# A change to a kernel

A Trainium2 kernel in raw Bass. Each change is traced through the code before it is run; then its result is given, and at the end why.

## The inputs

From the reference program:

~~~python
kernel_name = 'mk_gnn_resnorm_d4_gnn_r64_f388a5'
~~~

The reference program's inputs, by name, type and shape:

~~~text
x: float32 [50000, 256]
src: int32 [12500]
dst: int32 [12500]
edge_attr_64: float32 [12500, 64]
L0_gnn_W1: float32 [256, 8, 32]
L0_gnn_a_src1: float32 [8, 32]
L0_gnn_a_dst1: float32 [8, 32]
L0_gnn_b1: float32 [256]
L0_gnn_W2: float32 [256, 1, 256]
L0_gnn_a_src2: float32 [1, 256]
L0_gnn_a_dst2: float32 [1, 256]
L0_gnn_b2: float32 [256]
L1_gnn_Wq: float32 [256, 256]
L1_gnn_bq: float32 [256]
L1_gnn_Wk: float32 [256, 256]
L1_gnn_bk: float32 [256]
L1_gnn_Wv: float32 [256, 256]
L1_gnn_bv: float32 [256]
L2_gnn_W1: float32 [320, 256]
L2_gnn_b1: float32 [256]
L2_gnn_W2: float32 [256, 256]
L2_gnn_b2: float32 [256]
L2_gnn_Wg: float32 [320, 256]
L2_gnn_bg: float32 [256]
L2_gnn_gamma: float32 [256]
L2_gnn_beta: float32 [256]
L3_gnn_W_in: float32 [256, 256]
L3_gnn_b_in: float32 [256]
L3_gnn_W_out: float32 [256, 256]
L3_gnn_b_out: float32 [256]
~~~

## The kernel

This version passes the check below. Parts that the changes do not touch are left out, as marked.

~~~python
import itertools
from contextlib import ExitStack, contextmanager
import numpy as np
import concourse.bass as bass
from concourse import mybir
P = 128
F32 = mybir.dt.float32
I32 = mybir.dt.int32
ALU = mybir.AluOpType
ACT = mybir.ActivationFunctionType
AXX = mybir.AxisListType.X
BIG = 1e30
# ... lines 13 to 15 left out
class Stage:
    count = 0
    def __init__(self, nc):
        self.nc, self.sems, self.ctx = nc, [], ExitStack()
        Stage.count += 1
        self.tag = f"s{Stage.count}_"
    def __enter__(self):
        return self
    def sb(self, name, shape, dt=F32, n=None):
        if n is None:
            return self.ctx.enter_context(self.nc.sbuf_tensor(self.tag + name, shape, dt))
        return [self.ctx.enter_context(self.nc.sbuf_tensor(f"{self.tag}{name}{i}", shape, dt)) for i in range(n)]
    def ps(self, name, n):
        return [self.ctx.enter_context(self.nc.psum_tensor(f"{self.tag}{name}{i}", [P, 512], F32)) for i in range(n)]
    def sem(self, name, n=None):
        got = [self.nc.alloc_semaphore(self.tag + (name if n is None else f"{name}{i}")) for i in range(n or 1)]
        self.sems += got
        return got[0] if n is None else got
# ... lines 34 to 38 left out
def upto(sems, u, j, back=0, inc=1):
    n = len(sems)
    assert back <= n
    return sems[(u - back) % n], (j + 1 if u >= back else j + 0) * inc
class Chain:
    def __init__(self, eng, sem, per=None, turn=0):
        self.eng, self.sem, self.per = eng, sem, per
        self.base, self.k = (0 if per is None else turn * per), 0
# ... lines 47 to 49 left out
    def wait(self):
        self.eng.wait_ge(self.sem, self.base + self.k)
    def close(self):
        assert self.k == self.per, (self.k, self.per)
def heads(ap, h):
    return ap.rearrange("p (h j) -> p h j", h=h)
def col(ap, t):
    return ap[:, bass.ds(t, 1)]
def tile_of(tab, t):
    return tab[bass.ds(t, 1)].rearrange("o p d -> (o p) d")
class Net:
    def __init__(self, nc, a, ctx, edge_ctx):
        self.nc, self.a = nc, a
        self.N, self.D = a["x"].shape
        self.T = T = a["key_rows"].shape[0]
        self.R = R = T * P
        self.H, self.DE = 8, a["edge_attr_t"].shape[0]
        D, H = self.D, self.H
        self.C = C = D // P
        assert T % 4 == 0 and T <= P and C == 2 and self.N < OFF_TABLE
        dram = lambda name, shape, dt=F32: nc.dram_tensor(name, shape, dt).ap()
        self.proj_dst = dram("proj_dst", [T, P, D])
        self.out1 = dram("out1", [2 * R, D])
        self.x1 = dram("x1", [2 * R, D])
        self.x2 = dram("x2", [2 * R, D])
        self.msg = dram("msg", [T, P, D])
# ... lines 76 to 78 left out
        self.eq_tab = dram("eq_tab", [T, P, P])
        self.ends = dram("ends", [T, 2, D])
        self.rep = dram("rep", [self.N, 1], I32)
        sb = lambda name, shape, dt=F32: ctx.enter_context(nc.sbuf_tensor(name, shape, dt))
# ... lines 83 to 90 left out
        self.ident = sb("ident", [P, P])
        self.ones = sb("ones", [P, P])
        self.neg_half = sb("neg_half", [P, 8])
        self.index = sb("index", [P, T, 4], I32)
        self.upper = sb("upper", [T, T])
        self.table_row = sb("table_row", [P, T], I32)
        self.inv_deg = sb("inv_deg", [P, T])
        self.bound_row = sb("bound_row", [T, 1], I32)
        self.first_row = sb("first_row", [T, 1], I32)
        self.bound_node = sb("bound_node", [T, 1], I32)
# ... lines 101 to 108 stand in the diff
        self.w_m1 = sb("w_m1", [P, C, D])
        self.w_m1e = sb("w_m1e", [self.DE, D])
        self.w_g = sb("w_g", [P, C, D])
        self.w_ge = sb("w_ge", [self.DE + 1, D])
        self.w_m2 = sb("w_m2", [P, C, D])
        self.att2 = sb("att2", [P, 2, D])
        self.row_names = ["b_in"]
        self.rows1 = sb("rows1", [1, 1, D])
        self.key_in = sb("key_in", [P, T])
# ... lines 118 to 125 left out
        self.pen_last = sb("pen_last", [T, P])
        self.is_rep = sb("is_rep", [T, P])
        self.pos = sb("pos", [P, T])
# ... lines 129 to 144 stand in the diff
        self.diag = st.sb("seg_diag", [T, 2, H, T])
        self.ends = st.sb("seg_ends", [T, 2, H])
        self.cross = st.sb("seg_cross", [T, 2, H])
        self.ask = st.sem("seg_ask")
        self.got = st.sem("seg_got")
        self.bank = st.ps("seg_bank", 4)
        self.asked = 0
        self.given = 0
    def cross_pe(self, pe, n, is_max):
        T, net, nc, bank = self.T, self.net, self.net.nc, self.bank
# ... lines 155 to 172 left out
        T, net, nc, m = self.T, self.net, self.net.nc, n * P
        V = nc.vector
# ... lines 175 to 194 left out
    def max_dve(self, ch, tot, val, n):
        T, net, nc, m = self.T, self.net, self.net.nc, n * P
        V = nc.vector
# ... lines 198 to 210 left out
        half = (n + 1) // 2
# ... lines 212 to 226 left out
def setup(net):
    nc, a, T, D, H, C, N, R = net.nc, net.a, net.T, net.D, net.H, net.C, net.N, net.R
    with Stage(nc) as st:
# ... lines 230 to 237 left out
        prod = st.sb("prod", [P, D])
# ... lines 239 to 259 left out
        v_ready = st.sem("v_ready")
        v_used = st.sem("v_used")
# ... lines 262 to 268 stand in the diff
        loads = [
            (net.index[:, :, 0:2], a["index_cols"]), (key_in_i[:], a["key_in_cols"]), (key_int[:], a["key_rows"]),
            (net.w1x[:, :, 0:D], chunks(a["w1"])), (net.w1s[:, :, 0:D], chunks(a["w1"])), (net.w2[:], chunks(a["w2"])),
# ... lines 272 to 281 left out
        def _(sp):
            with nc.allow_non_contiguous_dma("three biases as columns, once"):
                for dst, src in loads:
                    sp.dma_start(dst, src).then_inc(loaded, 16)
# ... lines 286 to 334 left out
        def _(act):
            act.wait_ge(transposed, 1)
            for m in range(C):
                mv = nc.scalar.activation(w1t[:, m, :], bank[m][:, 0:D], ACT.Copy)
            mv.then_inc(w1t_ready, 1)
            act.wait_ge(transposed, 2)
            for c in range(C):
                mv = nc.scalar.activation(net.w12[:, c, :], bank[2 + c][:, 0:D], ACT.Copy)
            mv.then_inc(w12_ready, 1)
        @block.vector
        def _(dve):
# ... lines 346 to 379 left out
            for k in range(2):
                ch.wait()
                for c in range(C):
                    ch(V.tensor_copy(rep_col[:, c * P:(c + 1) * P], att_col[:, k, c:c + 1].broadcast_to([P, P])))
                ch.wait()
                dve.sem_inc(v_ready, 1)
# ... lines 386 to 391 stand in the diff
            ch(V.tensor_tensor(prod[:], prod[:], net.bc["b1"][:], ALU.mult))
            ch.wait()
            ch(V.tensor_reduce(net.b1_dot[:], prod[:], AXX, ALU.add))
# ... lines 395 to 454 left out
def ln_stats(net, dve, chain, j, S, ready, parts, var, slots=None):
    V = net.nc.vector
# ... lines 457 to 479 left out
    return net.nc.scalar.activation(out, x, ACT.Identity, bias=s[:, 12 + i:13 + i], scale=s[:, 20 + i:21 + i])
# ... lines 481 to 491 left out
def rows2(net, tab, t, i):
    return tab[bass.ds(t * P + i * net.R, P), :]
def keys_of(net, t):
    return net.a["key_out"][bass.ds(t, 1), :].broadcast_to([P, P])
# ... lines 496 to 498 left out
    G, POWERS, POWERED = 2, 4, 8
    def __init__(self, net, ctx, tag, units):
        nc = net.nc
        self.net, self.nc, self.D, self.C, self.N, self.tag, self.ctx = net, nc, net.D, net.C, net.N, tag, ctx
        self.rows = self.G * P
        self.units = units
        G, C, D = self.G, net.C, net.D
        self.U = self.sb("u", [P, G, D], 2)
# ... lines 507 to 510 left out
        self.S = self.sb("small", [P, 48], 2)
# ... lines 512 to 518 left out
    def sb(self, name, shape, n=None):
        if n is None:
            return self.ctx.enter_context(self.nc.sbuf_tensor(f"{self.tag}_{name}", shape, F32))
        return [self.ctx.enter_context(self.nc.sbuf_tensor(f"{self.tag}_{name}{i}", shape, F32)) for i in range(n)]
    def sem(self, name):
        return self.nc.alloc_semaphore(f"{self.tag}_{name}")
# ... lines 525 to 528 left out
    def past(eng, sem, value):
        if not isinstance(value, int) or value > 0:
            eng.wait_ge(sem, value)
    def transpose(self, pe, j, u):
        pe.wait_ge(self.x3_ready, j * 2 + (u + 1))
        self.past(pe, self.x3t_ready, j * 2 + u)
        for c in range(self.C):
            for g in range(self.G):
                mm = self.nc.tensor.transpose(self.tp[:, (2 * c + g) * P:(2 * c + g + 1) * P], self.X3[u][:, g, c * P:(c + 1) * P], self.net.ident[:])
        mm.then_inc(self.x3t_made, 1)
# ... lines 539 to 554 left out
        V, s = self.nc.vector, self.S[u]
# ... lines 556 to 559 left out
        V = self.nc.vector
        ch = Chain(dve, self.z_chain, 6, j * 2 + u)
# ... lines 562 to 570 left out
        V, s = self.nc.vector, self.S[u]
# ... lines 572 to 599 left out
        G, C, D = self.G, net.C, net.D
        self.XT = self.sb("xt", [P, C, G * P], 2)
        self.W = self.sb("w", [P, G, D], 2)
        self.HT = self.sb("ht", [P, C, G * P])
        self.xt_in = [self.sem(f"xt_loaded{u}") for u in range(2)]
        self.stored = [self.sem(f"stored{u}") for u in range(2)]
        self.ht_ready, self.out_made, self.w_made, self.w_ready, self.var5_ready, self.var5_eps, self.dev5, self.o_ready = (
            self.sem(n) for n in ("ht_ready", "out_made", "w_made", "w_ready", "var5_ready", "var5_eps", "dev5", "o_ready"))
        self.x3_free = self.w_made
    def banks(self, pr, tp, hd, op):
        self.pr, self.tp, self.hd, self.op = pr, tp, hd, op
# ... lines 611 to 614 left out
    def load(self, sp, j, u):
        self.past(sp, self.projected, j * 2 + (u - 1))
        row = self.first_row(j, u)
        sp.dma_start(self.XT[u][:], self.net.a["x_t"][:, bass.ds(row, self.rows)].rearrange("(c p) n -> p c n", p=P)).then_inc(self.xt_in[u], 16)
# ... lines 619 to 622 left out
        row = self.first_row(j, u)
# ... lines 624 to 669 left out
        V = self.nc.vector
# ... lines 671 to 674 left out
        V.tensor_tensor(self.W[u][:], self.W[u][:], self.net.bc["b_out"][:].unsqueeze(1).broadcast_to([P, self.G, self.D]), ALU.add).then_inc(self.w_ready, 1)
# ... lines 676 to 753 left out
        G, D = self.G, net.D
        self.X1 = self.sb("x1_rows", [P, G, D], 2)
        self.X2 = self.sb("x2_rows", [P, G, D], 2)
        self.H = self.sb("h_rows", [P, G, D], 2)
# ... lines 758 to 765 left out
        row = self.net.R + (2 * j + u) * self.rows
# ... lines 767 to 775 left out
        net, D = self.net, self.D
# ... lines 777 to 801 left out
        V, s = self.nc.vector, self.S[u]
# ... lines 803 to 806 left out
def project1(net):
    nc, a, D, C, T, H, R = net.nc, net.a, net.D, net.C, net.T, net.H, net.R
    NX, NH, AHEAD = 6, 4, 4
    with Stage(nc) as st:
        src = Sources(net, st.ctx)
        X = st.sb("a_x", [P, 2, D], n=NX)
        XT = st.sb("a_xt", [P, 4, P], n=2)
# ... lines 814 to 816 left out
        EQ = st.sb("a_equal", [P, P], n=NH)
        KI = st.sb("a_key_in", [P, T])
        got, k_in, hs_out, hd_out, eq_out = (st.sem(f"a_{n}", m) for n, m in (
            ("gathered", NX), ("keys_loaded", NH), ("hs_stored", NH), ("hd_stored", NH), ("equal_stored", NH)))
        tp_made, xt_ready, projected_d, projected_s, projected, hs_ready, hd_ready, eq_made, ki_ready = (st.sem(f"a_{n}") for n in (
            "transposed", "xt_ready", "projected_d", "projected_s", "projected", "hs_ready", "hd_ready", "equal_made", "key_in_ready"))
        hds, hss = (st.ps(f"a_ps_{n}", 2) for n in ("d", "s"))
        tps, prs = st.ps("a_ps", 2)
        src.banks(*st.ps("a_ps_rows", 2))
        TURNS = src.units + 5
        past = src.past
        block = st.ctx.enter_context(nc.Block())
        @block.sync
        def _(sp):
# ... lines 831 to 855 left out
            for n in range(NH):
                for done in (hs_out[n], hd_out[n], eq_out[n]):
                    sp.wait_ge(done, 16 * (T // NH))
            for u in range(2):
                for done in (src.x1_out[u], src.x2_out[u], src.h_out[u]):
                    sp.wait_ge(done, 16 * (src.units // 2))
        @block.gpsimd
        def _(gp):
            def get(t):
                if t < T:
                    past(gp, tp_made, t - NX + 1)
                    for i in range(2):
                        gather(net, X[t % NX][:, i, :], a["x"], net.index[:, t, i:i + 1]).then_inc(got[t % NX], 16)
# ... lines 869 to 879 left out
        def _(pe):
# ... lines 881 to 887 left out
            def project(t):
                if t < T:
                    hd, hs, xt = hds[t % 2], hss[t % 2], XT[t % 2]
# ... lines 891 to 901 stand in the diff
                    for c in range(C):
                        mm = nc.tensor.matmul(prs[:, t % 2 * D:(t % 2 + 1) * D], xt[:, c, :], net.w12[:, c, :], start=c == 0, stop=c == C - 1)
# ... lines 904 to 916 left out
        def _(act):
            def move_x(t):
                if t < T:
                    act.wait_ge(tp_made, t + 1)
                    past(act, projected, t - 1)
                    nc.scalar.activation(XT[t % 2][:].rearrange("p k e -> p (k e)"), tps[:, :], ACT.Copy).then_inc(xt_ready, 1)
            def move_hd(t):
                if t < T:
# ... lines 925 to 931 stand in the diff
                if v := src.at(j, u, 4):
                    src.silu_rows(act, *v)
# ... lines 934 to 946 left out
        def _(dve):
            V = nc.vector
            def move_hs(t):
                if t < T:
# ... lines 951 to 957 stand in the diff
                                        net.c12[:].unsqueeze(1).broadcast_to([P, 2, D]), ALU.add).then_inc(src.u_ready, 1)
            def equal(t):
                if t < T:
                    dve.wait_ge(k_in[t % NH], 16 * (t // NH + 1))
                    past(dve, eq_out[t % NH], 16 * (t // NH))
                    V.tensor_scalar(EQ[t % NH][:], KO[t % NH][:], KI[:, t:t + 1], None, ALU.is_equal).then_inc(eq_made, 1)
            V.tensor_copy(KI[:], net.key_in[:]).then_inc(ki_ready, 1)
# ... lines 965 to 985 left out
def softmax(net, layer):
    nc, T, H = net.nc, net.T, net.H
    n = 1 if layer == 2 else H
# ... lines 989 to 999 stand in the diff
        reps_out = st.sem("sm_reps_stored")
        srcs = [(L, h) for h in range(n)] + ([(S, h) for h in range(n)] if own else [])
        block = st.ctx.enter_context(nc.Block())
# ... lines 1003 to 1010 stand in the diff
                k_all = 2 * H if own else H
                for b in range(k_all // 4):
                    for k in range(4):
# ... lines 1014 to 1020 stand in the diff
            seg.cross_pe(pe, n, True)
            seg.cross_pe(pe, n, False)
            pe.wait_ge(w_ready, 1)
            for b in range(-(-len(srcs) // 4)):
                for i, (buf, h) in enumerate(srcs[4 * b:4 * b + 4]):
                    mm = nc.tensor.transpose(bank[b][:, i * T:(i + 1) * T], buf[:, h * P:(h + 1) * P], net.ident[0:T, 0:T])
                mm.then_inc(cols_ready, 1)
        @block.scalar
# ... lines 1029 to 1035 stand in the diff
                    dst = L if b < 2 else S
                    nc.scalar.activation(dst[:, (b % 2) * 4 * P:(b % 2 + 1) * 4 * P], bank[b][0:T, :], ACT.Copy).then_inc(rows_moved, 1)
            act.wait_ge(exp_ask, 1)
            if own:
                nc.scalar.activation(S[:, 0:m], S[:, 0:m], ACT.Exp)
            nc.scalar.activation(L[:, 0:m], L[:, 0:m], ACT.Exp).then_inc(exp_done, 1)
# ... lines 1042 to 1045 left out
        @block.vector
        def _(dve):
            V = nc.vector
# ... lines 1049 to 1057 stand in the diff
            else:
                dve.wait_ge(rows_moved, (2 * H if own else H) // 4)
            for buf in (L, S) if own else (L,):
# ... lines 1061 to 1096 left out
        if layer == 1:
            @block.gpsimd
            def _(gp):
                for t in range(T):
# ... lines 1101 to 1141 stand in the diff
    first(0)
# ... lines 1143 to 1230 stand in the diff
            ch(V.tensor_tensor(net.src_rep[:], net.src_rep[:], behind[:], ALU.subtract))
            ch.wait()
            ch(V.tensor_tensor(net.src_rep[:], net.src_rep[:], is_dst[:], ALU.mult))
            ch.wait()
# ... lines 1235 to 1240 stand in the diff
    with Stage(nc) as st:
        J = st.sb("c_junk", [P, D], n=2)
        got = st.sem("c_gathered", T // CHUNK)
        dot = st.sem("c_dot_ready")
        assert T % CHUNK == 0
        past = Unmet.past
        block = st.ctx.enter_context(nc.Block())
        @block.gpsimd
        def _(gp):
            for t in range(T):
                past(gp, dot, t - CHUNK + 1)
                gather(net, net.out1_src[:, t, :], net.out1, net.table_row[:, t:t + 1]).then_inc(got[t % CHUNK], 16)
        @block.vector
        def _(dve):
            for t in range(T):
                dve.wait_ge(got[t % CHUNK], 16 * (t // CHUNK + 1))
                past(dve, dot, t - 1)
                nc.vector.tensor_tensor_reduce(J[t % 2][:], net.out1_src[:, t, :], net.att2[:, 0, :], 1.0, 0.0, ALU.mult, ALU.add,
                                               net.dots2[:, 0, t:t + 1]).then_inc(dot, 1)
def gat2(net):
    nc, a, D, C, T, R = net.nc, net.a, net.D, net.C, net.T, net.R
    G, NB = 2, 3
    N = T // G
    with Stage(nc) as st:
        EQ = st.sb("d_equal", [P, G, P], n=NB)
        O = st.sb("d_out1", [P, G, D], n=NB)
        X = st.sb("d_x", [P, G, D], n=NB)
        A = st.sb("d_agg", [P, G, D], n=2)
        XT = st.sb("d_xt", [P, C, G * P], n=2)
        Y = st.sb("d_y", [P, G, D], n=3)
        S = st.sb("d_small", [P, 32], n=2)
        EF = st.sb("d_ends", [T, 2, D])
        eq_in, o_in, x_in = (st.sem(f"d_{n}", NB) for n in ("eq_loaded", "out1_loaded", "x_gathered"))
        ends_out, stored = (st.sem(f"d_{n}", m) for n, m in (("ends_stored", 2), ("x1_stored", 3)))
        (ends_in, scattered, cleared, weighted_ready, summed, agg_ready, b_ready, tp_made, xt_ready, projected, y_ready, chain, var, dev, shift, x1_ready) = (
            st.sem(f"d_{n}") for n in ("ends_loaded", "scattered", "x_cleared", "weighted", "summed", "agg_ready", "x_biased", "transposed", "xt_ready",
                                       "projected", "y_ready", "dve_chain", "var_ready", "dev_ready", "shift_ready", "x1_ready"))
        sums, tps, prs = (st.ps(f"d_ps_{n}", 2) for n in ("sums", "t", "p"))
        TURNS = N + 5
        past = Unmet.past
        tiles = lambda tab, k: tab[k * G * P:(k + 1) * G * P, :].rearrange("(g p) d -> p g d", p=P)
        two = lambda bank: bank[:, :].rearrange("p (g d) -> p g d", g=G)
        def rows(k):
            return (P, G) if k < N else (T, 1)
        block = st.ctx.enter_context(nc.Block())
        @block.sync
        def _(sp):
            def load(k):
                if k < N:
                    past(sp, summed, k - NB + 1)
                    sp.dma_start(EQ[k % NB][:], net.eq_tab[k * G:(k + 1) * G, :, :].rearrange("g p e -> p g e")).then_inc(eq_in[k % NB], 16)
                    past(sp, agg_ready, k - NB + 1)
                    sp.dma_start(O[k % NB][:], tiles(net.out1, k)).then_inc(o_in[k % NB], 16)
# ... lines 1294 to 1403 left out
            def weigh(k):
                if k < N:
                    dve.wait_ge(eq_in[k % NB], 16 * (k // NB + 1))
                    for g in range(G):
                        t = k * G + g
                        wt = V.tensor_scalar(EQ[k % NB][:, g, :], EQ[k % NB][:, g, :], net.scores[:, 0, t:t + 1], None, ALU.mult)
                    wt.then_inc(weighted_ready, 1)
# ... lines 1411 to 1456 left out
def project_qkv(net):
    nc, D, C, T, H = net.nc, net.D, net.C, net.T, net.H
    U, TURNS = 4, T // 4
    with Stage(nc) as st:
        X = st.sb("e_x", [P, 2, D], n=U)
        I = st.sb("e_i", [P, 2], I32, n=U)
        XT = st.sb("e_xt", [P, 4, P], n=2)
# ... lines 1464 to 1469 left out
        idx, got, tp, xt, pr, kv, qk, sc = (st.sem(f"e_{n}", U) for n in (
            "index_ready", "gathered", "transposed", "xt_ready", "projected", "kv_ready", "product_ready", "scored"))
        tps, qvs, kps = (st.ps(f"e_ps_{n}", 2) for n in ("t", "qv", "k"))
        block = st.ctx.enter_context(nc.Block())
        @block.sync
        def _(sp):
            for k, name in enumerate(("bq", "bv", "bk")):
                sp.dma_start(bias[:, k, :], net.a[name].partition_broadcast(P)).then_inc(bias_in, 16)
        @block.gpsimd
        def _(gp):
            with gp.Fori(0, TURNS) as j:
                for u in range(U):
                    hold(net, gp, *upto(tp, u, j, back=U))
                    nc.gpsimd.tensor_copy(I[u][:, 0:1], col(net.table_row, j * U + u)).then_inc(idx[u], 1)
                    nc.gpsimd.tensor_copy(I[u][:, 1:2], col(net.dst_row, j * U + u)).then_inc(idx[u], 1)
                    hold(net, gp, *upto(idx, u, j, inc=2))
                    for i in range(2):
                        gather(net, X[u][:, i, :], net.x1, I[u][:, i:i + 1]).then_inc(got[u], 16)
# ... lines 1488 to 1506 left out
            def turn(j, more):
                for u in range(U):
                    if more or u + 1 < U:
                        transposes(*following(U, j, u))
                    project(j, u)
# ... lines 1512 to 1524 left out
            def turn(j, more):
                for u in range(U):
                    if more or u + 1 < U:
                        move(*following(U, j, u))
                    keys_values(j, u)
# ... lines 1530 to 1550 left out
    nc, D, T, R, H = net.nc, net.D, net.T, net.R, net.H
    G, NB = 2, 4
    N = T // G
    with Stage(nc) as st:
        EQ = st.sb("f_equal", [P, G, P], n=NB)
        X = st.sb("f_x", [P, G, D], n=NB)
        M = st.sb("f_messages", [P, G, D], n=2)
        Y = st.sb("f_y", [P, G, D], n=4)
        S = st.sb("f_small", [P, 32], n=2)
        EF = st.sb("f_ends", [T, 2, D])
        eq_in, x_in = (st.sem(f"f_{n}", NB) for n in ("eq_loaded", "x_loaded"))
        ends_out, stored = (st.sem(f"f_{n}", m) for n, m in (("ends_stored", 2), ("x2_stored", 4)))
        ends_in, scattered, msg_ready, summed, y_ready, chain, var, dev, shift, x2_ready = (st.sem(f"f_{n}") for n in (
            "ends_loaded", "scattered", "messages_ready", "summed", "y_ready", "dve_chain", "var_ready", "dev_ready", "shift_ready", "x2_ready"))
        sums = st.ps("f_sums", 2)
        TURNS = N + 3
        past = Unmet.past
        tiles = lambda tab, k: tab[k * G * P:(k + 1) * G * P, :].rearrange("(g p) d -> p g d", p=P)
        two = lambda bank: bank[:, :].rearrange("p (g d) -> p g d", g=G)
        def rows(k):
            return (P, G) if k < N else (T, 1)
        block = st.ctx.enter_context(nc.Block())
        @block.sync
        def _(sp):
            def load(k):
                if k < N:
                    past(sp, summed, k - NB + 1)
                    sp.dma_start(EQ[k % NB][:], net.eq_tab[k * G:(k + 1) * G, :, :].rearrange("g p e -> p g e")).then_inc(eq_in[k % NB], 16)
                    past(sp, y_ready, k - NB + 1)
                    sp.dma_start(X[k % NB][:], tiles(net.x1, k)).then_inc(x_in[k % NB], 16)
# ... lines 1581 to 1628 left out
        def _(act):
            for k in range(N + 1):
                p, w = rows(k)
                act.wait_ge(shift, k + 1)
                if k < N:
                    act.wait_ge(ends_out[k % 2], 16 * (k // 2 + 1))
                for g in range(w):
                    mv = nc.scalar.activation(Y[k % 4][0:p, g, :], Y[k % 4][0:p, g, :], ACT.Identity, bias=S[k % 2][0:p, 22 + g:23 + g],
                                              scale=S[k % 2][0:p, 20 + g:21 + g])
                mv.then_inc(x2_ready, 1)
# ... lines 1639 to 1676 left out
def mlp(net):
    nc, a, D, C, T, R, DE = net.nc, net.a, net.D, net.C, net.T, net.R, net.DE
    G, NB = 2, 3
    N = T // G
    with Stage(nc) as st:
# ... lines 1682 to 1685 left out
        XT = st.sb("g_xt", [P, C, G * P], n=2)
# ... lines 1687 to 1719 left out
            def load(k):
                if k < N:
                    past(sp, gate_made, k - NB + 1)
                    sp.dma_start(A[k % NB][0:DE, :], a["edge_attr_t"][:, k * G * P:(k + 1) * G * P]).then_inc(attr_in[k % NB], 16)
                    past(sp, summed, k - NB + 1)
                    sp.dma_start(EQ[k % NB][:], net.eq_tab[k * G:(k + 1) * G, :, :].rearrange("g p e -> p g e")).then_inc(eq_in[k % NB], 16)
                    past(sp, b_ready, k - NB + 1)
                    past(sp, y_ready, k - NB + 1)
                    sp.dma_start(X2[k % NB][:], tiles(net.x2, k)).then_inc(x2_in[k % NB], 16)
# ... lines 1729 to 2029 left out
def diffuse(net):
    nc, D, T, R = net.nc, net.D, net.T, net.R
    tabs = [net.h, net.h2]
    NM, NY, AHEAD, CHUNK = 10, 5, 8, 10
# ... lines 2034 to 2138 left out
        def _(act):
            for c in range(T // CHUNK):
                act.dma_start(acc[:, c * CHUNK:(c + 1) * CHUNK, :],
                              net.h[c * CHUNK * P:(c + 1) * CHUNK * P, :].rearrange("(t p) d -> p t d", p=P)).then_inc(acc_in[c], 16)
            for c in range(4):
                rows = slice(R + c * (R // 4), R + (c + 1) * (R // 4))
                act.dma_start(net.h2[rows, :], net.h[rows, :]).then_inc(copied, 16)
            for i in range(TURNS):
                dn.turn_act(act, i // 2, i % 2)
# ... lines 2148 to 2174 left out
def output(net, tab):
# ... lines 2176 to 2178 left out
    with Stage(nc) as st:
        A = st.sb("j_a", [P, G, D], n=NB)
        X = st.sb("j_x", [P, G, D], n=NB)
        XT = st.sb("j_xt", [P, C, G * P], n=2)
# ... lines 2183 to 2196 left out
        def _(sp):
            def load(k):
                if k < U:
                    past(sp, tp_made, k - NB + 1)
                    sp.dma_start(A[k % NB][:], tiles(tab, k)).then_inc(a_in[k % NB], 16)
                    past(sp, y_ready, k - NB + 1)
                    sp.dma_start(X[k % NB][:], tiles(net.x3.rearrange("t p d -> (t p) d"), k)).then_inc(x_in[k % NB], 16)
            for k in range(U):
                load(k)
        @block.gpsimd
        def _(gp):
# ... lines 2208 to 2211 left out
            def write(k):
                if 0 <= k < U:
                    gp.wait_ge(o_ready, k + 1)
                    for g in range(G):
                        nc.gpsimd.indirect_dma_start(a["out"], bass.IndirectOffsetOnAxis(net.index[:, k * G + g, 2:3], 0), Y[k % 4][:, g, :], None,
                                                     bounds_check=N - 1, oob_is_err=False).then_inc(written[k % 4], 16)
# ... lines 2218 to 2244 left out
        def _(act):
# ... lines 2246 to 2257 left out
            def norm(k):
                if 0 <= k < U:
# ... lines 2260 to 2262 left out
                    nm.then_inc(o_ready, 1)
# ... lines 2264 to 2268 left out
        def _(dve):
            V = nc.vector
            def bias(k):
                if 0 <= k < U:
                    dve.wait_ge(x_in[k % NB], 16 * (k // NB + 1))
                    V.tensor_tensor(X[k % NB][:], X[k % NB][:], net.bc["b_out"][:].unsqueeze(1).broadcast_to([P, G, D]), ALU.add).then_inc(b_ready, 1)
            def join(k):
                if 0 <= k < U:
                    dve.wait_ge(projected, k + 1)
                    dve.wait_ge(b_ready, k + 1)
                    past(dve, written[k % 4], 16 * G * (k // 4))
                    V.tensor_tensor(Y[k % 4][:], two(prs[k % 2]), X[k % NB][:], ALU.add).then_inc(y_ready, 1)
# ... lines 2281 to 2289 left out
def build(nc, a):
    with ExitStack() as ctx:
# ... lines 2292 to 2305 stand in the diff
            mlp(net)
        tab = diffuse(net)
        output(net, tab)
def layouts(x, src, dst, edge_attr):
# ... lines 2310 to 2313 left out
    tiles = lambda v, fill: np.concatenate([v, np.full(pad, fill, v.dtype)]).reshape(T, P - 1)
    key = tiles(dst, N)
    before = np.concatenate([np.full((1, 1), -1, dst.dtype), key[:-1, -1:]])
    behind = np.concatenate([key[1:, :1], np.full((1, 1), -1, dst.dtype)])
    slot = lambda v: np.concatenate([v[:, :1], v], axis=1)
    index = np.stack([slot(tiles(src, 0)).T, slot(tiles(dst, 0)).T], axis=2)
# ... lines 2320 to 2355 left out
~~~

## The check

Each version is built for the chip and then run in the instruction-level simulator with its race detector on. The run must end, and the outputs must be finite and agree with the reference within bounds. A version can fail by a data race, a semaphore race, a deadlock, NaN or inf, wrong values, a read of memory that it has not written, or a refusal by the build. The simulator fills memory that was never written with NaN and refuses most reads of bytes that still belong to an earlier tile. The race detector takes semaphore waits and drains, with what follows from them, as order. Queue order serves between TensorE's matmuls and transposes, except in the row-tile case below; on another engine it does not order a compute instruction's write after an earlier compute instruction's read, whatever the distance. It also counts as data races, when nothing orders them, two engines on one PSUM bank and 32-partition quadrant, reads included; two matmuls from different row tiles of one tiling mode into one bank and quadrant; and two Pool instructions in which different Q7 cores both read or both write the same 16 partitions, the cores being counted from each operand's start partition. A wait on an engine's compute instruction covers its earlier compute instructions. Most reads of SBUF or PSUM bytes last written under another tensor's name are refused, padding included.

## Change 1, to the kernel above

~~~diff
--- before.py
+++ after.py
@@ -101,8 +101,8 @@
         self.real = sb("real", [P, 1])
         sb = lambda name, shape, dt=F32: edge_ctx.enter_context(nc.sbuf_tensor(name, shape, dt))
         self.bc.update({n: sb(f"{n}_bc", [P, D]) for n in self.bc_names[3:]})
-        self.w1x = sb("w1x", [P, C, D + 2 * H])
-        self.w1s = sb("w1s", [P, C, D + H])
+        self.w1x = sb("w1x", [P, C, D + 4 * H])
+        self.w1s = sb("w1s", [P, C, D + 3 * H])
         self.w2 = sb("w2", [P, C, D])
         self.w_qv = sb("w_qv", [P, C, 2 * D])
         self.w_k = sb("w_k", [P, C, D])
@@ -129,16 +129,15 @@
         self.rep_i = sb("rep_i", [P, T], I32)
         self.dst_row = sb("dst_row", [P, T], I32)
         self.src_rep = sb("src_rep", [P, T])
-        self.dots2 = sb("dots2", [P, 3, T])
+        self.dots2 = sb("dots2", [P, 5, T])
         self.b1_dot = sb("b1_dot", [P, 1])
-        self.scores = sb("scores", [P, 3 * H, T])
         self.passed = nc.alloc_semaphore("waits_passed")
 def hold(net, eng, sem, value):
     eng.wait_ge(sem, value)
     eng.sem_inc(net.passed, 1)
 class Segments:
-    def __init__(self, net, st):
-        T, H = net.T, net.H
+    def __init__(self, net, st, H):
+        T = net.T
         self.net, self.T = net, T
         self.fwd = st.sb("seg_fwd", [T, H * P])
         self.bwd = st.sb("seg_bwd", [T, H * P])
@@ -262,7 +261,7 @@
         diag_ready = st.sem("diag_ready")
         rows_ready = st.sem("rows_ready")
         cols_ready = st.sem("cols_ready")
-        seg = Segments(net, st)
+        seg = Segments(net, st, H)
         bank = st.ps("setup_bank", 4)
         block = st.ctx.enter_context(nc.Block())
         chunks = lambda ap: ap.rearrange("(c p) d -> p c d", p=P)
@@ -386,6 +385,14 @@
                 dve.wait_ge(folded, k + 2)
                 V.tensor_copy(net.att2[:, k, :], bank[1][:, 0:D]).then_inc(v_used, 1)
             dve.wait_ge(v_used, 2)
+            for c in range(C):
+                for k in range(2):
+                    ch.wait()
+                    ch(V.tensor_tensor(prod[:], net.w1s[:, c, 0:D], net.att2[:, 1 - k, :], ALU.mult))
+                    ch.wait()
+                    ch(V.tensor_reduce(net.w1s[:, c, D + (k + 1) * H:D + (k + 2) * H], heads(prod[:], H), AXX, ALU.add))
+                ch.wait()
+                ch(V.tensor_copy(net.w1x[:, c, D + 2 * H:D + 4 * H], net.w1s[:, c, D + H:D + 3 * H]))
             ch.wait()
             ch(V.tensor_tensor(prod[:], net.att2[:, 0, :], net.att2[:, 1, :], ALU.add))
             ch.wait()
@@ -891,11 +898,11 @@
                     pe.wait_ge(xt_ready, t + 1)
                     past(pe, hd_ready, t - 1)
                     for c in range(C):
-                        mm = nc.tensor.matmul(hd[:, 0:D + 2 * H], xt[:, 2 + c, :], net.w1x[:, c, 0:D + 2 * H], start=c == 0, stop=c == C - 1)
+                        mm = nc.tensor.matmul(hd[:, 0:D + 4 * H], xt[:, 2 + c, :], net.w1x[:, c, :], start=c == 0, stop=c == C - 1)
                     mm.then_inc(projected_d, 1)
                     past(pe, hs_ready, t - 1)
                     for c in range(C):
-                        mm = nc.tensor.matmul(hs[:, 0:D + H], xt[:, c, :], net.w1s[:, c, :], start=c == 0, stop=c == C - 1)
+                        mm = nc.tensor.matmul(hs[:, 0:D + 3 * H], xt[:, c, :], net.w1s[:, c, :], start=c == 0, stop=c == C - 1)
                     mm.then_inc(projected_s, 1)
                     if t % 2 == 0:
                         past(pe, src.u_ready, t // 2)
@@ -925,7 +932,7 @@
                     act.wait_ge(projected_d, t + 1)
                     past(act, hd_out[t % NH], 16 * (t // NH))
                     nc.scalar.activation(HD[t % NH][:], hds[t % 2][:, 0:D], ACT.Copy)
-                    nc.scalar.activation(net.scores[:, 0:2 * H, t], hds[t % 2][:, D:D + 2 * H], ACT.Copy).then_inc(hd_ready, 1)
+                    nc.scalar.activation(net.scores[:, 0:4 * H, t], hds[t % 2][:, D:D + 4 * H], ACT.Copy).then_inc(hd_ready, 1)
             move_x(0)
             for i in range(TURNS):
                 j, u = i // 2, i % 2
@@ -951,7 +958,7 @@
                     dve.wait_ge(projected_s, t + 1)
                     past(dve, hs_out[t % NH], 16 * (t // NH))
                     V.tensor_copy(HS[t % NH][:], hss[t % 2][:, 0:D])
-                    V.tensor_copy(net.scores[:, 2 * H:3 * H, t], hss[t % 2][:, D:D + H]).then_inc(hs_ready, 1)
+                    V.tensor_copy(net.scores[:, 4 * H:7 * H, t], hss[t % 2][:, D:D + 3 * H]).then_inc(hs_ready, 1)
                     if t % 2:
                         dve.wait_ge(projected, t + 1)
                         V.tensor_tensor(src.U[t // 2 % 2][:], prs[:, :].rearrange("p (g d) -> p g d", g=2),
@@ -989,11 +996,12 @@
     own = layer != 3
     m = n * P
     with Stage(nc) as st:
-        L = st.sb("sm_logits", [T, H * P])
-        S = st.sb("sm_own", [T, H * P])
-        W = st.sb("sm_work", [T, H * P])
-        dots = st.sb("sm_dots", [T, 3 * P])
-        seg = Segments(net, st)
+        wide = max(n, 2)
+        L = st.sb("sm_logits", [T, wide * P])
+        S = st.sb("sm_own", [T, wide * P])
+        W = st.sb("sm_work", [T, wide * P])
+        dots = st.sb("sm_dots", [T, 5 * P])
+        seg = Segments(net, st, wide)
         bank = st.ps("sm_bank", 4)
         rows_ready, rows_moved, exp_ask, exp_done, w_ready, cols_ready, chain = (st.sem(f"sm_{x}") for x in (
             "rows_ready", "rows_moved", "exp_ask", "exp_done", "weights_ready", "cols_ready", "dve_chain"))
@@ -1003,8 +1011,8 @@
         @block.tensor
         def _(pe):
             if layer == 2:
-                for k in range(3):
-                    mm = nc.tensor.transpose(bank[0][0:T, k * P:(k + 1) * P], net.dots2[:, k, :], net.ident[:])
+                for k in range(5):
+                    mm = nc.tensor.transpose(bank[k // 4][0:T, k % 4 * P:(k % 4 + 1) * P], net.dots2[:, k, :], net.ident[:])
                 mm.then_inc(rows_ready, 1)
                 seg.cross_pe(pe, 2, False)
             else:
@@ -1014,7 +1022,7 @@
                         row, out = 4 * b + k, bank[b][0:T, k * P:(k + 1) * P]
                         if layer == 1 and row < H:
                             nc.tensor.matmul(out, net.scores[:, row, :], net.ident[:], start=True, stop=False)
-                            mm = nc.tensor.matmul(out, net.scores[:, 2 * H + row, :], net.ident[:], start=False, stop=True)
+                            mm = nc.tensor.matmul(out, net.scores[:, 4 * H + row, :], net.ident[:], start=False, stop=True)
                         else:
                             mm = nc.tensor.transpose(out, net.scores[:, row, :], net.ident[:])
                     mm.then_inc(rows_ready, 1)
@@ -1029,7 +1037,8 @@
         def _(act):
             if layer == 2:
                 act.wait_ge(rows_ready, 1)
-                nc.scalar.activation(dots[:], bank[0][0:T, 0:3 * P], ACT.Copy).then_inc(rows_moved, 1)
+                nc.scalar.activation(dots[:, 0:4 * P], bank[0][0:T, :], ACT.Copy)
+                nc.scalar.activation(dots[:, 4 * P:5 * P], bank[1][0:T, 0:P], ACT.Copy).then_inc(rows_moved, 1)
             else:
                 for b in range((2 * H if own else H) // 4):
                     act.wait_ge(rows_ready, b + 1)
@@ -1049,9 +1058,9 @@
             ch = Chain(dve, chain)
             if layer == 2:
                 dve.wait_ge(rows_moved, 1)
-                for k in (1, 2):
-                    ch(V.tensor_tensor(dots[:, k * P:(k + 1) * P], dots[:, k * P:(k + 1) * P], net.is_rep[:], ALU.mult))
                 seg.sum_dve(ch, W, dots[:, P:3 * P], 2)
+                ch.wait()
+                ch(V.tensor_tensor(W[:, 0:2 * P], W[:, 0:2 * P], dots[:, 3 * P:5 * P], ALU.add))
                 ch.wait()
                 ch(V.scalar_tensor_tensor(L[:, 0:P], dots[:, 0:P], net.b1_dot[0:T, :], W[:, 0:P], ALU.add, ALU.add))
                 ch(V.scalar_tensor_tensor(S[:, 0:P], W[:, 0:P], net.b1_dot[0:T, :], W[:, P:2 * P], ALU.add, ALU.add))
@@ -1101,41 +1110,6 @@
                     nc.gpsimd.indirect_dma_start(net.rep, bass.IndirectOffsetOnAxis(net.index[:, t, 2:3], 0), net.index[:, t, 3:4], None,
                                                  bounds_check=net.N - 1, oob_is_err=False).then_inc(reps_out, 16)
                 gp.wait_ge(reps_out, 16 * T)
-class Tiles:
-    def __init__(self, net, st, n):
-        self.net, self.n, self.w = net, n, net.D // 2
-        self.keys = st.sb("keys_out", [P, P], I32, n=n)
-        self.eq = st.sb("equal", [P, P], n=n)
-        self.msg = st.sb("messages", [P, net.D], n=n)
-        assert n * self.w <= 512
-        self.pair = st.ctx.enter_context(net.nc.psum_tensor(st.tag + "sum_banks", [P, 2, 512], F32))
-        self.summed = [st.sem(f"summed_{s}_", n) for s in range(2)]
-        self.msg_ready = [st.sem(f"msg_ready_{s}_", n) for s in range(2)]
-        self.first_carry = st.sem("first_carry")
-    def half(self, s, u, rows=P):
-        return self.pair[0:rows, s, u * self.w:(u + 1) * self.w]
-    def total(self, u):
-        return self.pair[:, :, u * self.w:(u + 1) * self.w]
-    def halves(self, ap):
-        return ap.rearrange("p (s w) -> p s w", s=2)
-    def start(self, dve):
-        for s in range(2):
-            self.net.nc.vector.memset(self.half(s, self.n - 1, 1), 0.0).then_inc(self.first_carry, 1)
-        dve.wait_ge(self.first_carry, 2)
-    def equal(self, dve, u, j):
-        net = self.net
-        dve.wait_ge(*upto(self.summed[1], u, j, back=self.n))
-        return net.nc.vector.tensor_scalar(self.eq[u][:], self.keys[u][:], col(net.key_in, j * self.n + u), None, ALU.is_equal)
-    def carry(self, dve, u, j):
-        for s in range(2):
-            dve.wait_ge(*upto(self.summed[s], u, j, back=1))
-            self.net.nc.vector.tensor_copy(self.msg[u][0:1, s * self.w:(s + 1) * self.w],
-                                           self.half(s, (u - 1) % self.n, 1)).then_inc(self.msg_ready[s][u], 1)
-    def sum_pe(self, pe, u, j):
-        for s in range(2):
-            pe.wait_ge(*upto(self.msg_ready[s], u, j))
-            self.net.nc.tensor.matmul(self.half(s, u), self.eq[u][:], self.msg[u][:, s * self.w:(s + 1) * self.w],
-                                      start=True, stop=True).then_inc(self.summed[s][u], 1)
 def following(n, j, u):
     return (j, u + 1) if u + 1 < n else (j + 1, 0)
 def turns_ahead(eng, turns, first, turn):
@@ -1143,88 +1117,110 @@
     with eng.Fori(0, turns - 1) as j:
         turn(j, True)
     turn(turns - 1, False)
-def weighted(net, out, x, k, n, t):
-    return net.nc.vector.tensor_tensor(heads(out, n), heads(x, n),
-                                       net.scores[:, k:k + n, bass.ds(t, 1)].broadcast_to([P, n, net.D // n]), ALU.mult)
 def gat1(net):
-    nc, a, D, T, H = net.nc, net.a, net.D, net.T, net.H
-    U, TURNS = 4, T // 4
+    nc, D, T, R, H = net.nc, net.D, net.T, net.R, net.H
+    G, NB = 2, 4
+    N = T // G
     with Stage(nc) as st:
-        ti = Tiles(net, st, n=U)
-        X = st.sb("b_x", [P, 2, D], n=U)
-        A = st.sb("b_own", [P, D], n=U)
-        O = st.sb("b_out", [P, D], n=U)
-        J = st.sb("b_junk", [P, 2, D], n=U)
-        d2 = st.sb("b_dots", [P, 2], n=U)
-        x_in, k_in, wx, aux, o_dst, dots, done, stored = (st.sem(f"b_{n}", U) for n in (
-            "x_loaded", "keys_loaded", "weighted", "own_weighted", "out_ready", "dots_ready", "tile_done", "stored"))
+        EQ = st.sb("b_equal", [P, G, P], n=NB)
+        X = st.sb("b_x", [P, G, 2, D], n=NB)
+        M = st.sb("b_messages", [P, G, 2, D], n=2)
+        O = st.sb("b_out", [P, G, D], n=3)
+        EF = st.sb("b_ends", [T, 2, D])
+        prod = st.sb("b_products", [P, 2, H, T])
         is_dst = st.sb("b_is_dst", [P, T])
         behind = st.sb("b_behind", [P, T])
-        reps_in, rows = st.sem("b_reps_loaded"), st.sem("b_rows_chain")
+        eq_in, x_in = (st.sem(f"b_{n}", NB) for n in ("eq_loaded", "x_loaded"))
+        ends_out, stored = (st.sem(f"b_{n}", m) for n, m in (("ends_stored", 2), ("out1_stored", 3)))
+        ends_in, scattered, msg_ready, summed, o_ready, reps_in, rows_chain, dots_chain = (st.sem(f"b_{n}") for n in (
+            "ends_loaded", "scattered", "messages_ready", "summed", "out1_ready", "reps_loaded", "rows_chain", "dots_chain"))
+        sums = st.ps("b_sums", 2)
+        past = Unmet.past
+        two = lambda bank: bank[:, :].rearrange("p (g d) -> p g d", g=G)
+        tiles = lambda tab, k: tab[k * G * P:(k + 1) * G * P, :].rearrange("(g p) d -> p g d", p=P)
         block = st.ctx.enter_context(nc.Block())
+        @block.sync
+        def _(sp):
+            def load(k):
+                if k < N:
+                    past(sp, summed, k - NB + 1)
+                    sp.dma_start(EQ[k % NB][:], net.eq_tab[k * G:(k + 1) * G, :, :].rearrange("g p e -> p g e")).then_inc(eq_in[k % NB], 16)
+                    past(sp, msg_ready, k - NB + 1)
+                    sp.dma_start(X[k % NB][:, :, 0, :], tiles(net.out1[R:2 * R, :], k)).then_inc(x_in[k % NB], 16)
+                    sp.dma_start(X[k % NB][:, :, 1, :], net.proj_dst[k * G:(k + 1) * G, :, :].rearrange("g p d -> p g d")).then_inc(x_in[k % NB], 16)
+            for k in range(N):
+                load(k)
+        @block.scalar
+        def _(act):
+            for k in range(N):
+                act.wait_ge(o_ready, k + 1)
+                act.dma_start(net.ends[k * G:(k + 1) * G, :, :].rearrange("g r d -> r g d"), O[k % 3][0:2, :, :]).then_inc(ends_out[k % 2], 16)
+                act.dma_start(tiles(net.out1, k), O[k % 3][:]).then_inc(stored[k % 3], 16)
+            for u in range(2):
+                act.wait_ge(ends_out[u], 16 * (N // 2))
+            act.dma_start(EF[:], net.ends[:, :, :]).then_inc(ends_in, 16)
         @block.gpsimd
         def _(gp):
             for t in range(T):
                 gather(net, net.rep_i[:, t:t + 1], net.rep, net.index[:, t, 0:1]).then_inc(reps_in, 16)
-        @block.sync
-        def _(sp):
-            def load(j, u):
-                sp.wait_ge(*upto(aux, u, j, back=U))
-                sp.dma_start(X[u][:, 0, :], rows2(net, net.out1, j * U + u, 1)).then_inc(x_in[u], 16)
-                sp.dma_start(X[u][:, 1, :], tile_of(net.proj_dst, j * U + u)).then_inc(x_in[u], 16)
-                sp.dma_start(ti.keys[u][:], keys_of(net, j * U + u)).then_inc(k_in[u], 16)
-            with sp.Fori(0, TURNS) as j:
-                for u in range(U):
-                    load(j, u)
-        @block.scalar
-        def _(act):
-            with act.Fori(0, TURNS) as j:
-                for u in range(U):
-                    act.wait_ge(*upto(o_dst, u, j))
-                    act.dma_start(rows2(net, net.out1, j * U + u, 0), O[u][:]).then_inc(stored[u], 16)
-            for u in range(U):
-                act.wait_ge(stored[u], 16 * TURNS)
+            gp.wait_ge(o_ready, N + 1)
+            for u in range(3):
+                gp.wait_ge(stored[u], 16 * len(range(u, N, 3)))
+            for k, index in enumerate((net.bound_row, net.first_row)):
+                nc.gpsimd.indirect_dma_start(net.out1, bass.IndirectOffsetOnAxis(index[:, 0:1], 0), O[N % 3][0:T, 0, :], None,
+                                             bounds_check=2 * R - 1, oob_is_err=False).then_inc(scattered, 16)
+                gp.wait_ge(scattered, 16 * (k + 1))
         @block.tensor
         def _(pe):
-            with pe.Fori(0, TURNS) as j:
-                for u in range(U):
-                    ti.sum_pe(pe, u, j)
+            for k in range(N + 1):
+                past(pe, o_ready, k - 1)
+                if k == N:
+                    pe.wait_ge(ends_in, 16)
+                    nc.tensor.matmul(sums[k % 2][0:T, 0:D], net.upper[:], EF[:, 0, :], start=True, stop=True).then_inc(summed, 1)
+                else:
+                    pe.wait_ge(eq_in[k % NB], 16 * (k // NB + 1))
+                    pe.wait_ge(msg_ready, k + 1)
+                    for g in range(G):
+                        mm = nc.tensor.matmul(sums[k % 2][:, g * D:(g + 1) * D], EQ[k % NB][:, g, :], M[k % 2][:, g, 0, :], start=True, stop=True)
+                    mm.then_inc(summed, 1)
         @block.vector
         def _(dve):
             V = nc.vector
-            ti.start(dve)
-            def messages(j):
-                for u in range(U):
-                    t = j * U + u
-                    dve.wait_ge(*upto(k_in, u, j, inc=16))
-                    ti.equal(dve, u, j)
-                    dve.wait_ge(*upto(x_in, u, j, inc=32))
-                    weighted(net, ti.msg[u][:], X[u][:, 0, :], 0, H, t).then_inc(wx[u], 1)
-                    dve.wait_ge(*upto(o_dst, u, j, back=U))
-                    weighted(net, A[u][:], X[u][:, 1, :], H, H, t).then_inc(aux[u], 1)
-                    dve.wait_ge(*upto(wx, u, j))
-                    ti.carry(dve, u, j)
-            def turn(j, more):
-                dve.wait_ge(*upto(ti.summed[1], U - 1, j))
-                for u in range(U):
-                    dve.wait_ge(*upto(aux, u, j))
-                    dve.wait_ge(*upto(stored, u, j, back=U, inc=16))
-                    V.tensor_tensor(ti.halves(O[u][:]), ti.total(u), ti.halves(A[u][:]), ALU.add).then_inc(o_dst[u], 1)
-                if more:
-                    messages(j + 1)
-                for u in range(U):
-                    t = j * U + u
-                    dve.wait_ge(*upto(o_dst, u, j))
-                    for k in range(2):
-                        V.tensor_tensor_reduce(J[u][:, k, :], O[u][:], net.att2[:, 1 - k, :], 1.0, 0.0, ALU.mult, ALU.add,
-                                               d2[u][:, k:k + 1]).then_inc(dots[u], 1)
-                    dve.wait_ge(*upto(dots, u, j, inc=2))
-                    V.tensor_copy(net.dots2[:, 1:3, bass.ds(t, 1)], d2[u][:].unsqueeze(2)).then_inc(done[u], 1)
-            turns_ahead(dve, TURNS, messages, turn)
-            ch = Chain(dve, rows)
+            def weigh(k):
+                if k < N:
+                    dve.wait_ge(x_in[k % NB], 32 * (k // NB + 1))
+                    past(dve, o_ready, k - 1)
+                    for g in range(G):
+                        t = k * G + g
+                        wt = V.tensor_tensor(heads(M[k % 2][:, g, :, :].rearrange("p a d -> p (a d)"), 2 * H),
+                                             heads(X[k % NB][:, g, :, :].rearrange("p a d -> p (a d)"), 2 * H),
+                                             net.scores[:, 0:2 * H, t:t + 1].broadcast_to([P, 2 * H, D // H]), ALU.mult)
+                    wt.then_inc(msg_ready, 1)
+            def join(k):
+                if 0 <= k <= N:
+                    dve.wait_ge(summed, k + 1)
+                    past(dve, stored[k % 3], 16 * (k // 3))
+                    past(dve, ends_out[(k - 3) % 2], 16 * ((k - 3) // 2 + 1))
+                    if k == N:
+                        V.tensor_tensor(O[k % 3][0:T, 0, :], sums[k % 2][0:T, 0:D], EF[:, 1, :], ALU.add).then_inc(o_ready, 1)
+                    else:
+                        V.tensor_tensor(O[k % 3][:], two(sums[k % 2]), M[k % 2][:, :, 1, :], ALU.add).then_inc(o_ready, 1)
+            weigh(0)
+            dots = Chain(dve, dots_chain)
+            for i, (w, at) in enumerate(((0, 5 * H), (H, 2 * H))):
+                dots.wait()
+                dots(V.tensor_tensor(prod[:], net.scores[:, at:at + 2 * H, :].rearrange("p (k h) t -> p k h t", k=2),
+                                     net.scores[:, w:w + H, :].unsqueeze(1).broadcast_to([P, 2, H, T]), ALU.mult))
+                dots.wait()
+                dots(V.tensor_reduce(net.dots2[:, 1 + 2 * i:3 + 2 * i, :], prod[:].rearrange("p k h t -> p k t h"), AXX, ALU.add))
+            for i in range(1, N):
+                weigh(i)
+                join(i - 1)
+            join(N - 1)
+            ch = Chain(dve, rows_chain)
             dve.wait_ge(reps_in, 16 * T)
             ch(V.tensor_copy(net.src_rep[:], net.rep_i[:]))
-            ch(V.tensor_scalar(behind[:], net.pos[:], float(net.R), None, ALU.add))
+            ch(V.tensor_scalar(behind[:], net.pos[:], float(R), None, ALU.add))
             ch.wait()
             ch(V.tensor_scalar(is_dst[:], net.src_rep[:], 0.0, None, ALU.is_ge))
             ch.wait()
@@ -1235,6 +1231,7 @@
             ch(V.tensor_tensor(net.src_rep[:], net.src_rep[:], behind[:], ALU.add))
             ch.wait()
             ch(V.tensor_copy(net.table_row[:], net.src_rep[:]))
+            join(N)
 def gather_out1(net):
     nc, D, T = net.nc, net.D, net.T
     CHUNK = 10
@@ -2292,14 +2289,15 @@
         with ExitStack() as edge_ctx:
             net = Net(nc, a, ctx, edge_ctx)
             setup(net)
-            project1(net)
-            softmax(net, 1)
-            gat1(net)
-            with nc.sbuf_tensor("out1_src", [P, net.T, net.D], F32) as net.out1_src:
+            with nc.sbuf_tensor("scores_1", [P, 7 * net.H, net.T], F32) as net.scores:
+                project1(net)
+                softmax(net, 1)
+                gat1(net)
+            with nc.sbuf_tensor("scores_2", [P, 2, net.T], F32) as net.scores, nc.sbuf_tensor("out1_src", [P, net.T, net.D], F32) as net.out1_src:
                 gather_out1(net)
                 softmax(net, 2)
                 gat2(net)
-            with nc.sbuf_tensor("v_edge", [P, net.T, net.D], F32) as net.v_edge:
+            with nc.sbuf_tensor("scores_3", [P, net.H, net.T], F32) as net.scores, nc.sbuf_tensor("v_edge", [P, net.T, net.D], F32) as net.v_edge:
                 project_qkv(net)
                 softmax(net, 3)
                 attend(net)
~~~

### Trace

1. The hunks in diff order.
 - Net: `w1x` grows to D+4H columns and `w1s` to D+3H. `dots2` grows to 5 rows, and `scores` leaves Net.
 - Segments takes H as an argument.
 - setup: passes H to `Segments`, and DVE folds `att2` into new columns of `w1s` and `w1x`.
 - project1: wider matmuls into `hd` and `hs`, and wider moves into `scores` (rows 0:4H and 4H:7H).
 - softmax: buffers sized by `wide`, five dot rows over bank 0 and bank 1, row index 4H, mask removed, own dots added.
 - `Tiles` and `weighted` are removed.
 - gat1 is rewritten with `EQ`, `X` (4 slots), `M` (2), `O` (3), `EF`, `prod`, two `sums` banks, `ends_out` (2 semaphores) and `stored` (3).
 - build: three differently sized `scores` tensors.

2. Setup fold. `dve.wait_ge(v_used, 2)` precedes the reads of `att2`. Could `prod` be overwritten while the reduce reads it? Each multiply and each reduce has `ch.wait()` before it, and the copy to `w1x` and the next use of `prod` also follow a wait. With D=256 and H=8, k=0 fills w1s columns 264:272 from `att2[1]` and k=1 fills 272:280 from `att2[0]`. The copy fills w1x columns 272:288. Every new column is written before project1 reads it.

3. project1. The outputs have 288 and 280 fp32 columns, below the 512 of one PSUM bank. Scores rows 0:32 come from hd and rows 32:56 from hs, so the tensor of 7H=56 rows is filled exactly. Row 4H+row is the old source logit, which matches the softmax index. Rows 5H:7H are source dots and 2H:4H destination dots. The ready increments stay on the second move of each pair.

4. softmax layer 2. Transposes k=0..3 fill bank 0 and k=4 fills bank[1] columns 0:128. ScalarE waits `rows_ready` 1, which is attached to the last transpose, then moves both. `dots` has 5P columns, all written. Is n=1 too small for the two-column sum? `wide = max(n, 2)` gives 2, so W and the segment buffers hold 2P. The addition of `dots[:, 3P:5P]` stands between two `ch.wait()` calls. The bodies of `sum_dve` and `cross_pe` are left out, so nothing is claimed about them.

5. Removal of the mask. The old code computed dots of complete output rows, kept the representative, and summed over the segment. The new code sums message dots over the segment and adds the own dot. By linearity the value is the same if slot 0 carries zero message weight. The lines that mask slot 0 are left out.

6. `scores` names. scores_1 has 56 rows, all written by project1; scores_2 has 2 rows and scores_3 has 8, filled through `cols_ready` moves or project_qkv lines partly left out. The printed reads index rows 0:56, then 0. No printed read exceeds its tensor.

7. gat1 loads. load(4) waits `summed` 1 before EQ slot 0 and `msg_ready` 1 before X slot 0. weigh(0) waits x_in[0] at 32, weigh(4) at 64. The two DMAs for tile 4 are issued only after weigh(0) has passed its wait, so the counts 32 and 64 cannot be mixed. EQ has the same gate through `summed`.

8. M and PSUM. weigh(2) overwrites M[0] after `o_ready` 1, which is join(0), and join(0) followed matmul 0. PE at k=2 waits `o_ready` 1 before writing sums[0]. At k=N it waits N-1, so join(N-2) has released the bank. Each matmul has start and stop true, hence no interleaved open group. The banks are ordered.

9. The dots chain. `prod` for i=1 is written after a wait on the reduce of i=0. The first pair uses weights 0:H with source dots 5H:7H into dots2 rows 1:3; the second uses H:2H with destination dots 2H:4H into rows 3:5. These match steps 3 and 4.

10. `stored`. join(3) waits stored[0] at 16 and only then raises `o_ready` to 4, which releases store 3 on stored[0]. Successive stores of one semaphore are therefore separated by a wait. At N the threshold 16·(N//3) is the number of earlier stores in that residue. These closings hold.

11. `ends_out` has two semaphores while O has three buffers. join issues `past(dve, ends_out[(k - 3) % 2], 16 * ((k - 3) // 2 + 1))`. For k=0,1,2 the values are -1, 0, 0, so nothing is waited on. For k=3 the wait is ends_out[0] ≥ 16, meant for tile 0. Who can increment ends_out[0] by then? The ScalarE loop sends ends of tile 0 after `o_ready` 1 and ends of tile 2 after `o_ready` 3. join(2) runs before join(3), so `o_ready` is already 3. ScalarE has no wait on ends_out[0] between the two DMAs.

12. Does another wait order ends 0 before ends 2? join(1) and join(2) wait only on `summed`; their `stored` thresholds are 0. PE waits concern o_ready, eq_in and msg_ready. None comes from a DMA's completion on ends 0. Both DMAs may be in flight with +16 each on ends_out[0]. The Trainium skill's DMA page says completion is not FIFO per issuing engine, and warns that two in-flight DMAs sharing one semaphore let a wait pass on the wrong increments.

13. Could `stored[0] ≥ 16`, waited on just before, repair it? That store is a separate DMA issued after ends 0, and it does not prevent ends 2 from having been issued earlier than join(3). Its completion semaphore is not that of ends 0. The final waits of ScalarE at 16·(N//2) need every increment and are sound, but the intermediate one is not. A middle trip, k=5, waits ends_out[0] ≥ 32 for tiles 0 and 2 while the DMA of tile 4 can already be incrementing it. The same pattern recurs at each k from 3 on, the final k=N included when ends N-1 is in flight.

14. Tail of gat1. ScalarE gathers `EF` after all ends have landed; PE waits `ends_in` 16, and DVE reaches EF through `summed`. gpsimd waits `o_ready` N+1 and all stores before scattering O[N%3], and the two scatters are separated by waits. EF row 0 includes the own term; whether its slot-0 weight is zero rests on lines left out.

15. Weighing. The fold, banks, slots and dot indices come out consistent. The sharing of `ends_out[0]` by tiles 0 and 2 at the wait of join(3) does not depend on data; it depends only on the lack of an ordering edge, which a race detector would see. Hidden softmax masking is a smaller doubt about values. The forecast is a semaphore race in gat1.

Verdict before the run: it fails with a semaphore race (chance of passing: 24 in 100).

### Result

The version failed with a semaphore race.

~~~text
SemaphoreRace: DVE (I-9711) waits for semaphore $132 s4_b_ends_stored0 >= 16, which can be met by Activation (I-8955) (incremented it to 16) and also by Activation (I-8961) (incremented it to 32): on hardware the wait may pass after either.
~~~

## Trying a fix

Steps 11 and 12 found it: DVE (I-9711) is the `>= 16` wait of `join(3)` on `b_ends_stored0`; Activation I-8955 and I-8961 are the ends DMAs of k=0 and k=2. Repair: one `ends_out` semaphore per `O` buffer, with matching thresholds.

~~~diff
--- before.py
+++ after.py
@@ -1132,5 +1132,5 @@
         behind = st.sb("b_behind", [P, T])
         eq_in, x_in = (st.sem(f"b_{n}", NB) for n in ("eq_loaded", "x_loaded"))
-        ends_out, stored = (st.sem(f"b_{n}", m) for n, m in (("ends_stored", 2), ("out1_stored", 3)))
+        ends_out, stored = (st.sem(f"b_{n}", m) for n, m in (("ends_stored", 3), ("out1_stored", 3)))
         ends_in, scattered, msg_ready, summed, o_ready, reps_in, rows_chain, dots_chain = (st.sem(f"b_{n}") for n in (
             "ends_loaded", "scattered", "messages_ready", "summed", "out1_ready", "reps_loaded", "rows_chain", "dots_chain"))
@@ -1155,8 +1155,8 @@
             for k in range(N):
                 act.wait_ge(o_ready, k + 1)
-                act.dma_start(net.ends[k * G:(k + 1) * G, :, :].rearrange("g r d -> r g d"), O[k % 3][0:2, :, :]).then_inc(ends_out[k % 2], 16)
+                act.dma_start(net.ends[k * G:(k + 1) * G, :, :].rearrange("g r d -> r g d"), O[k % 3][0:2, :, :]).then_inc(ends_out[k % 3], 16)
                 act.dma_start(tiles(net.out1, k), O[k % 3][:]).then_inc(stored[k % 3], 16)
-            for u in range(2):
-                act.wait_ge(ends_out[u], 16 * (N // 2))
+            for u in range(3):
+                act.wait_ge(ends_out[u], 16 * len(range(u, N, 3)))
             act.dma_start(EF[:], net.ends[:, :, :]).then_inc(ends_in, 16)
         @block.gpsimd
@@ -1201,5 +1201,5 @@
                     dve.wait_ge(summed, k + 1)
                     past(dve, stored[k % 3], 16 * (k // 3))
-                    past(dve, ends_out[(k - 3) % 2], 16 * ((k - 3) // 2 + 1))
+                    past(dve, ends_out[k % 3], 16 * (k // 3))
                     if k == N:
                         V.tensor_tensor(O[k % 3][0:T, 0, :], sums[k % 2][0:T, 0:D], EF[:, 1, :], ALU.add).then_inc(o_ready, 1)
~~~

`join(k)` now waits for the ends DMA of k-3 before raising `o_ready` to k+1, which alone releases the next DMA on `ends_out[k % 3]`. The threshold 16·(k//3) counts exactly the earlier ones, also at k=N, and the final waits cover every residue. One more semaphore is a small cost. The remaining risk is a second fault, chiefly values resting on the left-out softmax masks of slot 0. Chance of passing: 84 in 100.

The patched version passed the check.

The run confirms that the patched version passes the whole check (not run on a chip), so no second fault showed. The three hunks, not tested apart, cure the race: two ends DMAs on one semaphore are now separated by a `join` wait. O keeps its three buffers, and the price is one semaphore. The masking of slot 0 that the forecast doubted was a guess at left-out lines, and the outputs agreed.

## Why change 1 failed

The rule is that of the check's semaphore races: where the increments are DMAs', as here, an increment that a wait did not count, and that no earlier wait shows to have landed, is safe only when ordered after the wait or after the increments it counted. The Trainium skill's DMA page asks likewise for one semaphore per in-flight slot. Before the change `gat1` had no ends DMA. Its store used `stored[u]`, one for each of four `O` buffers, and DVE waited for the earlier store before raising `o_dst[u]`.

On a chip the wait itself can pass early. Harm is unclear (not run): `stored[k % 3]` is also waited on, and that page says a later descriptor's completion on one queue of an SDMA engine implies earlier reads finished. If the store covers the engines of the earlier ends DMA, it protects `O[0]`; the engine split is not printed.

The trace in hindsight. The forecast was right, by the real cause. Steps 11 and 12 decided it.

Step 13 is false in "the final k=N included when ends N-1 is in flight". `join(N)` first waits `summed` N+1, whose matmul follows `ends_in` 16, issued after ScalarE waited for every ends DMA; N-1 has landed. The waits that a later ends DMA in flight can help to meet are those of k=3 to N-1. Step 11 gives the value for k=0 as -1; the printed expression gives -16, and nothing is waited on either way.

Step 6 is false in "rows 0:56, then 0": softmax 3 prints reads of `scores_3` rows 0 to 7, still inside its 8.

Steps 4, 5, 6 and 14 rested partly on left-out lines. The patched version keeps the masking and cross-segment code, which settles those doubts for this check.

To carry over. When a rewrite rotates buffers over n slots, check that each DMA semaphore waited on for reuse rotates so that each increment the wait does not count is ordered after that wait, or after the increments it counts; here two semaphores served three buffers, and neither order held.
